# Layout of the DRAM scratch that stacks query and key halves, its loads and semaphore counts, and the schedule slots of the feature-map preparation

A Trainium2 kernel in raw Bass, reviewed for correctness before it was run.

## The reference

~~~python
import numpy as np
import jax
import jax.numpy as jnp
def _softmax(x, axis=-1):
    return jax.nn.softmax(x, axis=axis)
def _gelu(x):
    return jax.nn.gelu(x, approximate=True)
def _silu(x):
    return jax.nn.silu(x)
def _sigmoid(x):
    return jax.nn.sigmoid(x)
def _layernorm(x, axis=-1, eps=1e-05):
    m = jnp.mean(x, axis=axis, keepdims=True)
    v = jnp.var(x, axis=axis, keepdims=True)
    return (x - m) / jnp.sqrt(v + eps)
def _scatter_add(tgt, idx, src, axis=0):
    return tgt.at[idx].add(src)
def _segment_sum(src, seg, n):
    return jax.ops.segment_sum(src, seg, n)
kernel_name = 'mk_decoder_preln_d1_seqx_r4_d85932'
def setup_inputs(seed: int=0):
    np.random.seed(seed)
    _w = jnp.asarray
    def _rec_inputs():
        import jax
        import jax.numpy as jnp
        _rk = jax.random.key(seed)
        x = 0.0002417 + 0.9998 * jax.random.normal(jax.random.fold_in(_rk, 1), (4, 512, 256), jnp.float32)
        _lenS = 512 - jax.random.randint(jax.random.fold_in(_rk, 7), (4,), 0, max(1, 512 // 4) + 1, jnp.int32)
        _lenS2 = 64 - jax.random.randint(jax.random.fold_in(_rk, 8), (4,), 0, max(1, 64 // 4) + 1, jnp.int32)
        _ctx_1024P = jax.random.normal(jax.random.fold_in(_rk, 11), (4, 16, 256), jnp.float32)
        _ctx_1024c = jax.random.dirichlet(jax.random.fold_in(_rk, 511), 0.3 * jnp.ones((16,), jnp.float32), (4, 64))
        _ctx_1024t = jnp.einsum('bsk,bkd->bsd', _ctx_1024c, _ctx_1024P)
        _ctx_1024t = _ctx_1024t * jax.lax.rsqrt(jnp.mean(jnp.square(_ctx_1024t)) + 1e-12) * 0.953939
        ctx_1024 = 7.22013e-05 + 1.00017 * (_ctx_1024t + 0.3 * jax.random.normal(jax.random.fold_in(_rk, 611), (4, 64, 256), jnp.float32))
        return (x, ctx_1024)
    x, ctx_1024 = _rec_inputs()
    def _L0_attn_setup():
        import jax, jax.numpy as jnp
        import numpy as np
        KEY_DIM = 16
        key = jax.random.key(seed)
        k1, k2, k3, k4, k5 = jax.random.split(key, 5)
        B, N, D, H, KD, VD = (2, 512, 256, 16, 16, 64)
        return {'x': jax.random.normal(k1, (B, N, D), dtype=jnp.float32), 'query_proj': jax.random.normal(k2, (H, KD, D), dtype=jnp.float32) * 0.02, 'key_proj': jax.random.normal(k3, (H, KD, D), dtype=jnp.float32) * 0.02, 'value_proj': jax.random.normal(k4, (H, VD, D), dtype=jnp.float32) * 0.02, 'output_proj': jax.random.normal(k5, (D, H, VD), dtype=jnp.float32) * 0.02}
    _L0_attn_all = _L0_attn_setup()
    _L0_attn_in = {k: v for k, v in _L0_attn_all.items() if k in ('query_proj', 'key_proj', 'value_proj', 'output_proj')}
    del _L0_attn_all
    def _L0_xattn_setup():
        import jax, jax.numpy as jnp
        import numpy as np
        EMBED = 256
        HEADS = 16
        HEAD_DIM = EMBED // HEADS
        EXP_DIM = 2 * HEAD_DIM
        def _feature_map(x, fm_w, fm_b):
            z = jnp.einsum('nshd,ed->nshe', x, fm_w) + fm_b
            return jnp.concatenate([jnp.exp(z), jnp.exp(-z)], axis=-1)
        key = jax.random.key(seed)
        ks = jax.random.split(key, 7)
        N, S = (4, 512)
        values = jax.random.normal(ks[0], (N, S, EMBED), dtype=jnp.float32)
        keys_ = jax.random.normal(ks[1], (N, S, EMBED), dtype=jnp.float32)
        query = jax.random.normal(ks[2], (N, S, EMBED), dtype=jnp.float32)
        fm_w = jnp.eye(HEAD_DIM, dtype=jnp.float32) + 0.02 * jax.random.normal(ks[3], (HEAD_DIM, HEAD_DIM), dtype=jnp.float32)
        fm_b = 0.02 * jax.random.normal(ks[4], (HEAD_DIM,), dtype=jnp.float32)
        fc_w = jax.random.normal(ks[5], (EMBED, HEADS * EXP_DIM), dtype=jnp.float32) * (1.0 / np.sqrt(HEADS * EXP_DIM))
        fc_b = jnp.zeros((EMBED,), dtype=jnp.float32)
        return {'values': values, 'keys': keys_, 'query': query, 'fm_w': fm_w, 'fm_b': fm_b, 'fc_w': fc_w, 'fc_b': fc_b}
    _L0_xattn_all = _L0_xattn_setup()
    _L0_xattn_in = {k: v for k, v in _L0_xattn_all.items() if k in ('fm_w', 'fm_b', 'fc_w', 'fc_b')}
    del _L0_xattn_all
    def _L0_ffn_setup():
        import jax, jax.numpy as jnp
        import numpy as np
        DIM = 256
        def _reference_tuple_inner(x, W_r, W_k, W_v, mu_r, mu_k):
            B, T, C = x.shape
            x_prev = jnp.concatenate([jnp.zeros((B, 1, C), x.dtype), x[:, :-1, :]], axis=1)
            xr = mu_r * x + (1.0 - mu_r) * x_prev
            xk = mu_k * x + (1.0 - mu_k) * x_prev
            r = jax.nn.sigmoid(jnp.einsum('btc,dc->btd', xr, W_r))
            k = jnp.einsum('btc,dc->btd', xk, W_k)
            k_act = jnp.square(jax.nn.relu(k))
            out = r * jnp.einsum('btc,dc->btd', k_act, W_v)
            new_state = x[:, -1, :]
            return (out, new_state)
        key = jax.random.key(seed)
        ks = jax.random.split(key, 6)
        B, T, C = (8, 512, DIM)
        x = jax.random.normal(ks[0], (B, T, C), dtype=jnp.float32)
        s = 1.0 / np.sqrt(C)
        W_r = jax.random.uniform(ks[1], (C, C), jnp.float32, -s, s)
        W_k = jax.random.uniform(ks[2], (C, C), jnp.float32, -s, s)
        W_v = jax.random.uniform(ks[3], (C, C), jnp.float32, -s, s)
        mu_r = jax.random.uniform(ks[4], (C,), jnp.float32)
        mu_k = jax.random.uniform(ks[5], (C,), jnp.float32)
        return {'x': x, 'W_r': W_r, 'W_k': W_k, 'W_v': W_v, 'mu_r': mu_r, 'mu_k': mu_k}
    _L0_ffn_all = _L0_ffn_setup()
    _L0_ffn_in = {k: v for k, v in _L0_ffn_all.items() if k in ('W_r', 'W_k', 'W_v', 'mu_r', 'mu_k')}
    del _L0_ffn_all
    return {'x': x, 'ctx_1024': ctx_1024, 'L0_attn_query_proj': _L0_attn_in['query_proj'], 'L0_attn_key_proj': _L0_attn_in['key_proj'], 'L0_attn_value_proj': _L0_attn_in['value_proj'], 'L0_attn_output_proj': _L0_attn_in['output_proj'], 'L0_xattn_fm_w': _L0_xattn_in['fm_w'], 'L0_xattn_fm_b': _L0_xattn_in['fm_b'], 'L0_xattn_fc_w': _L0_xattn_in['fc_w'], 'L0_xattn_fc_b': _L0_xattn_in['fc_b'], 'L0_ffn_W_r': _L0_ffn_in['W_r'], 'L0_ffn_W_k': _L0_ffn_in['W_k'], 'L0_ffn_W_v': _L0_ffn_in['W_v'], 'L0_ffn_mu_r': _L0_ffn_in['mu_r'], 'L0_ffn_mu_k': _L0_ffn_in['mu_k']}
def reference(x, ctx_1024, L0_attn_query_proj, L0_attn_key_proj, L0_attn_value_proj, L0_attn_output_proj, L0_xattn_fm_w, L0_xattn_fm_b, L0_xattn_fc_w, L0_xattn_fc_b, L0_ffn_W_r, L0_ffn_W_k, L0_ffn_W_v, L0_ffn_mu_r, L0_ffn_mu_k):
    import jax
    import jax.numpy as jnp
    def _L0_attn_ref(x, query_proj, key_proj, value_proj, output_proj):
        import jax, jax.numpy as jnp
        import numpy as np
        KEY_DIM = 16
        q = jnp.einsum('bnd,hkd->bnhk', x, query_proj)
        k = jnp.einsum('bnd,hkd->bnhk', x, key_proj)
        v = jnp.einsum('bnd,hvd->bnhv', x, value_proj)
        sim = jnp.einsum('bnkh,bmhk->bnhm', q, k)
        scale = jnp.asarray(1.0 / np.sqrt(KEY_DIM), dtype=sim.dtype)
        attn = jax.nn.softmax(sim * scale, axis=1)
        o = jnp.einsum('bnhm,bmhv->bnhv', attn, v)
        return jnp.einsum('bnhv,dhv->bnd', o, output_proj)
    def _L0_xattn_ref(values, keys, query, fm_w, fm_b, fc_w, fc_b):
        import jax, jax.numpy as jnp
        import numpy as np
        EMBED = 256
        HEADS = 16
        HEAD_DIM = EMBED // HEADS
        EXP_DIM = 2 * HEAD_DIM
        def _feature_map(x, fm_w, fm_b):
            z = jnp.einsum('nshd,ed->nshe', x, fm_w) + fm_b
            return jnp.concatenate([jnp.exp(z), jnp.exp(-z)], axis=-1)
        N, S, _ = query.shape
        v = values.reshape(N, -1, HEADS, HEAD_DIM)
        k = keys.reshape(N, -1, HEADS, HEAD_DIM)
        q = query.reshape(N, -1, HEADS, HEAD_DIM)
        v, k, q = (_feature_map(x, fm_w, fm_b) for x in (v, k, q))
        scores = jnp.einsum('nqhd,nkhd->nhqk', q, k) / jnp.sqrt(jnp.float32(EMBED))
        attn = jax.nn.softmax(scores, axis=-1)
        out = jnp.einsum('nhql,nlhd->nqhd', attn, v)
        out = out.reshape(N, S, HEADS * EXP_DIM)
        return out @ fc_w.T + fc_b
    def _L0_ffn_ref(x, W_r, W_k, W_v, mu_r, mu_k):
        import jax, jax.numpy as jnp
        import numpy as np
        DIM = 256
        def _reference_tuple_inner(x, W_r, W_k, W_v, mu_r, mu_k):
            B, T, C = x.shape
            x_prev = jnp.concatenate([jnp.zeros((B, 1, C), x.dtype), x[:, :-1, :]], axis=1)
            xr = mu_r * x + (1.0 - mu_r) * x_prev
            xk = mu_k * x + (1.0 - mu_k) * x_prev
            r = jax.nn.sigmoid(jnp.einsum('btc,dc->btd', xr, W_r))
            k = jnp.einsum('btc,dc->btd', xk, W_k)
            k_act = jnp.square(jax.nn.relu(k))
            out = r * jnp.einsum('btc,dc->btd', k_act, W_v)
            new_state = x[:, -1, :]
            return (out, new_state)
        return _reference_tuple_inner(x, W_r, W_k, W_v, mu_r, mu_k)[0]
    x = x + _L0_attn_ref(_layernorm(x, axis=-1), L0_attn_query_proj, L0_attn_key_proj, L0_attn_value_proj, L0_attn_output_proj)
    x = x + _L0_xattn_ref(ctx_1024, ctx_1024, _layernorm(x, axis=-1), L0_xattn_fm_w, L0_xattn_fm_b, L0_xattn_fc_w, L0_xattn_fc_b)
    x = x + _L0_ffn_ref(_layernorm(x, axis=-1), L0_ffn_W_r, L0_ffn_W_k, L0_ffn_W_v, L0_ffn_mu_r, L0_ffn_mu_k)
    return x
_drawn_inputs = setup_inputs
def setup_inputs(seed=0):
    import zlib
    import numpy as np
    out = dict(_drawn_inputs(seed))
    spreads = {'L0_xattn_fc_b': (0.0, 0.747)}
    factors = {'L0_attn_query_proj': 8.0,
     'L0_attn_key_proj': 8.0,
     'L0_attn_value_proj': 7.287,
     'L0_attn_output_proj': 7.612,
     'L0_ffn_W_r': 8.0,
     'L0_ffn_W_k': 5.746,
     'L0_ffn_W_v': 5.421,
     'L0_ffn_mu_r': 8.0,
     'L0_ffn_mu_k': 8.0}
    for name, (base, spread) in spreads.items():
        noise = np.random.default_rng([zlib.crc32(name.encode()), seed]).standard_normal(out[name].shape)
        drawn = base * np.exp(spread * noise) if base else spread * noise
        out[name] = jnp.asarray(drawn.astype(out[name].dtype))
    for name, factor in factors.items():
        out[name] = (out[name] * factor).astype(out[name].dtype)
    return out
~~~

## The kernel before

This version passed the check below.

Parts that the change does not touch are left out, as marked.

~~~python
from contextlib import ExitStack
import concourse.bass as bass
from concourse import mybir
F32 = mybir.dt.float32
F32R = mybir.dt.float32r
ALU = mybir.AluOpType
ACT = mybir.ActivationFunctionType
AX_X = mybir.AxisListType.X
P = 128
B, N, D = 4, 512, 256
H, KD, VD = 16, 16, 64
L, FE = 64, 32
EPS = 1e-5
DC = D // P
NT = N // P
NP = H // 2
HALF = N // 2
QUADS = B * NP * 2
TILES = 4 * QUADS
BATCH = 256
S_BANKS, AV_BANKS, MISC_BANKS = 4, 1, 3
E_RING = 12
X_RING = 3
STACK = 4
V_ON_DVE = (1, 3)
X_TILES = 4
BANKED = {"first", "t1", "qk", "v", "op", "t2", "kv", "kf", "z", "xs", "pt", "pv", "fc", "t3", "fr", "fk", "fv"}
PLAN = [
# ... lines 29 to 115 left out
LAST = [
# ... lines 117 to 176 left out
DEFER = [
# ... lines 178 to 192 left out
FIRST = [
    ("warm", (0, 2), dict(pe=-1187)),
    ("warm", (1, 2), dict(pe=-1349)),
    ("warm", (2, 2), dict(pe=-823)),
    ("ln1", (0,), dict(dve=-1673, pool=-1674, do=-1613)),
    ("ln1", (1,), dict(dve=-1626, pool=-1626, do=-1460)),
    ("cut", ("first",), dict(act=-1586, dve=-1583)),
    ("cut", ("qk",), dict(act=-910, dve=-907)),
    ("t1", (0,), dict(dve=-965, pe=-855, act=-966)),
    ("t1", (1,), dict(pe=-705, act=-699, dve=-727)),
    ("first", (0,), dict(pe=-282, act=-235, dve=-282)),
    ("first", (1,), dict(pe=-126, act=-128, dve=-77)),
    ("qk", (0, 0), dict(dve=-620, sp=-615, pe=-617, act=-561)),
    ("qk", (0, 1), dict(pe=-376, act=-368, dve=-413, sp=-375)),
    ("cut", ("v0",), dict(act=-576, dve=-579)),
    ("cut", ("v1",), dict(act=-312, pool=-311)),
    ("ld", (1,), dict(sp=-111)),
    ("load", ("o",), dict(sp=-1334)),
    ("ld", (2,), dict(sp=17)),
    ("load", ("x1",), dict(sp=-1)),
    ("load", ("fc",), dict(sp=-355)),
    ("load", ("rest",), dict(sp=-2172)),
    ("load", ("feat",), dict(sp=-822)),
    ("v", (0, 0), dict(pe=27, act=24)),
    ("v", (0, 1), dict(pe=14, dve=23)),
    ("v", (0, 2), dict(pe=-5, act=-24)),
    ("v", (0, 3), dict(pe=15, dve=31)),
]
ONCE = [
    ("cut", ("o",), dict(act=-195, pool=-202)),
    ("cut", ("fc",), dict(act=267, pool=262)),
    ("feat", (), dict(dve=-190, act=-192)),
    ("kf", (0,), dict(pe=57, act=73)),
    ("kf", (1,), dict(pe=163, act=165)),
    ("warm", (3, 1), dict(pe=1751)),
    ("warm", (4, 1), dict(pe=2626)),
    ("warm", (5, 1), dict(pe=1912)),
    ("warm", (6, 1), dict(pe=2680)),
    ("warm", (7, 1), dict(pe=1530)),
    ("warm", (8, 1), dict(pe=1811)),
]
ATTENTION = dict(scores=12, weigh=42, max=(11, 12), exp=(17, 17, 18, 18), rsum=27, scale=22, ot_hi=39, ot_lo=44)
def orders():
    rows = []
    for name, args, at in FIRST + ONCE:
        rows.append((name, 0, args, at))
    for name, args, at in LAST:
        rows.append((name, B - 1, args, {eng: B * BATCH + slot for eng, slot in at.items()}))
    for name, args, at in DEFER:
        rows.append((name, B - 2, args, {eng: B * BATCH + slot for eng, slot in at.items()}))
    deferred = {(name, args) for name, args, _ in DEFER}
    for name, off, args, at in PLAN:
        for b in range(B):
            r = b - off
            if 0 <= r < B and not (b == B - 2 and (name, args) in deferred):
                rows.append((name, b, args, {eng: r * BATCH + slot for eng, slot in at.items()}))
    out = {eng: [] for eng in ("pe", "act", "dve", "pool", "sp")}
    for q in range(QUADS):
        at, a = 16 * q, ATTENTION
        out["pe"] += [(at + a["scores"], "scores", 0, (q,)), (at + a["weigh"], "weigh", 0, (q,))]
        out["dve"] += [(at + a["max"][i], "max", 0, (q, i)) for i in range(2)]
        out["act"] += [(at + a["exp"][k], "exp", 0, (q, k)) for k in range(4)]
# ... lines 255 to 259 left out
    for name, b, args, at in rows:
        for eng, slot in at.items():
            if eng == "do":
                out["dve"].append((slot, name + "_do", b, args))
            else:
                out[eng].append((slot, name, b, args))
    return {eng: sorted(units, key=lambda u: u[0]) for eng, units in out.items()}
# ... lines 267 to 270 left out
def bank_uses(order):
    uses, had = {}, [0] * (MISC_BANKS + S_BANKS)
    n, scored = 0, 0
    for _, name, b, args in order:
        if name == "scores":
            scored = args[0] + 1
        if name in BANKED:
            ring = MISC_BANKS if 0 < scored < QUADS else MISC_BANKS + S_BANKS
            for unit in bank_units(name, b, args):
                uses[unit] = (n % ring, had[n % ring])
# ... lines 281 to 287 left out
def build(nc, x, ctx_t, wqk, wv, wo, fm_t, fm_b, wfc, fc_b, wffn, mu, ident, sign, signs, wfirst, out):
# ... lines 289 to 291 left out
    with ExitStack() as ctx:
        def sb(name, shape, dt=F32):
            return ctx.enter_context(nc.sbuf_tensor(name, shape, dt))
        def sem(name):
            return ctx.enter_context(nc.semaphore(name))
        x_sb = sb("x_sb", [P, X_RING * NT, D])
        wqk_hi, wqk_lo = sb("wqk_hi", [P, DC, 2 * H * KD], F32R), sb("wqk_lo", [P, DC, 2 * H * KD], F32R)
        wv_hi, wv_lo = sb("wv_hi", [P, DC, H * VD], F32R), sb("wv_lo", [P, DC, H * VD], F32R)
        wo_hi, wo_lo = sb("wo_hi", [P, NP, D], F32R), sb("wo_lo", [P, NP, D], F32R)
        wfc_hi, wfc_lo = sb("wfc_hi", [P, 4, D], F32R), sb("wfc_lo", [P, 4, D], F32R)
        wffn_sb = sb("wffn_sb", [P, 3, DC, D])
        fm_sb = sb("fm_sb", [P, 2, 4, 2, KD])
        fm_hi, fm_lo = sb("fm_hi", [P, 2, P], F32R), sb("fm_lo", [P, 2, P], F32R)
        fmb = sb("fmb", [P, 1])
# ... lines 306 to 318 left out
        qkt_hi, qkt_lo = sb("qkt_hi", [P, N], F32R), sb("qkt_lo", [P, N], F32R)
        q_st, k_st = sb("q_st", [P, STACK, N], F32R), sb("k_st", [P, STACK, N], F32R)
        v_sb = sb("v_sb", [P, NT, H, VD])
        e_sb = sb("e_sb", [P, E_RING, N])
        nmax = sb("nmax", [P, 8])
        esum = sb("esum", [P, 4, 4])
        rsum = sb("rsum", [P, 4, 4])
        ot_hi, ot_lo = sb("ot_hi", [P, 4, N], F32R), sb("ot_lo", [P, 4, N], F32R)
        kf = sb("kf", [P, 4, B, 2, L])
        kblk = sb("kblk", [P, 4, 2, L])
        vblk = sb("vblk", [P, NP, 2 * FE])
        xt2_hi, xt2_lo = sb("xt2_hi", [P, DC, HALF], F32R), sb("xt2_lo", [P, DC, HALF], F32R)
        qf = sb("qf", [P, 4, HALF])
        sx = sb("sx", [P, X_TILES, 512])
        xmax = sb("xmax", [P, 4, 8])
        xsum = sb("xsum", [P, 4, 8])
        xrec = sb("xrec", [P, 4, 8])
        pt_sb = sb("pt_sb", [P, NP, HALF])
        oxt_hi, oxt_lo = sb("oxt_hi", [P, 4, HALF], F32R), sb("oxt_lo", [P, 4, HALF], F32R)
        xt3 = sb("xt3", [P, DC, 1 + N])
        mix_r, mix_k = sb("mix_r", [P, DC, HALF]), sb("mix_k", [P, DC, HALF])
        gate = sb("gate", [P, 2, D])
        kact = sb("kact", [P, DC, HALF])
        wqk_raw = qf[:, :, :].rearrange("p g n -> p (g n)").rearrange("p (c n) -> p c n", c=DC)
        wfc_raw = qf
        wv_raw = pt_sb[:, :, :].rearrange("p g n -> p (g n)").rearrange("p (c n) -> p c n", c=DC)
        wo_raw = v_sb[:, :, H // 2:, :].rearrange("p t h v -> p t (h v)")
        as_raw = "p (t i) n -> p t (i n)"
        first_raw, first_hi_w, first_lo_w = (mix_k[:, :, :].rearrange("p c n -> p (c n)").rearrange("p (o w) -> p o w", o=2),
                                             oxt_hi[:, 0:2, :], oxt_lo[:, 0:2, :])
        ctx_sb = mix_r
        s_pair = [ctx.enter_context(nc.psum_tensor(f"s_pair{i}", [P, 2, 512], F32)) for i in range(S_BANKS // 2)]
        av_bank = [ctx.enter_context(nc.psum_tensor(f"av_bank{i}", [P, 512], F32)) for i in range(AV_BANKS)]
        m_bank = [ctx.enter_context(nc.psum_tensor(f"m_bank{i}", [P, 512], F32)) for i in range(MISC_BANKS)]
        m_bank += [s_pair[i // 2][:, i % 2, :] for i in range(S_BANKS)]
        q_parts = nc.dram_tensor("q_parts", (2, 8, 2, KD, N), F32, kind="Internal").ap()
        k_parts = nc.dram_tensor("k_parts", (2, 8, KD, 2, N), F32, kind="Internal").ap()
        x_in, x_half_in = [sem(f"x_in{b}") for b in range(B)], sem("x_half_in")
        wqk_in, wv_in, wo_in, wfc_in, id_in = (sem(f"{n}_in") for n in ("wqk", "wv", "wo", "wfc", "id"))
        fm_zero, fm_in, ctx_in, post_in = sem("fm_zero"), sem("fm_in"), sem("ctx_in"), sem("post_in")
        stack_in = [[sem(f"{o}_stack_in{i}") for i in range(STACK)] for o in "qk"]
        stack_out = [[sem(f"{o}_parts_out{c}") for c in range(2)] for o in "qk"]
        res_out = [sem(f"res_out{i}") for i in range(2)]
        filled = [sem(f"filled{i}") for i in range(MISC_BANKS + S_BANKS)]
        emptied = [sem(f"emptied{i}") for i in range(MISC_BANKS + S_BANKS)]
        consts_set, zeros_set, fm_ready, fm_cut = sem("consts_set"), sem("zeros_set"), sem("fm_ready"), sem("fm_cut")
        cut_hi = {w: sem(f"{w}_hi_cut") for w in ("first", "qk", "v0", "v1", "fc", "o")}
        cut_lo = {w: sem(f"{w}_lo_cut") for w in ("first", "qk", "v0", "v1", "fc", "o")}
        signs_in, first_in, first_hi = sem("signs_in"), sem("first_in"), sem("first_hi")
        var_ready = [sem("var_ready1"), sem("var_ready23")]
        rstd_ready = [sem("rstd_ready1"), sem("rstd_ready23")]
        xn_ready = [sem("xn_ready1"), sem("xn_ready23")]
        dve_chain, pool_chain = sem("dve_chain"), sem("pool_chain")
        xt_hi_ready, qk_hi_ready = sem("xt_hi_ready"), sem("qk_hi_ready")
        scores_ready, nmax_ready, exp_ready = sem("scores_ready"), sem("nmax_ready"), sem("exp_ready")
        rsum_ready, v_scaled, av_done = sem("rsum_ready"), sem("v_scaled"), sem("av_done")
        ot_hi_ready, ot_ready = sem("ot_hi_ready"), sem("ot_ready")
        bias_added, kblk_ready = sem("bias_added"), sem("kblk_ready")
        xt2_hi_ready, oxt_hi_ready = sem("xt2_hi_ready"), sem("oxt_hi_ready")
        xexp_ready, xrec_ready, xp_ready = sem("xexp_ready"), sem("xrec_ready"), sem("xp_ready")
        mix_ready, relu_ready, kact_ready, res_ready = (sem("mix_ready"), sem("relu_ready"),
                                                        sem("kact_ready"), sem("res_ready"))
        block = ctx.enter_context(nc.Block())
        def bank(unit):
            return m_bank[uses[unit][0]]
        def wait_filled(eng, unit):
            i, before = uses[unit]
# ... lines 386 to 402 left out
        def apply_norm(eng, k, b, half):
            i = k > 1
            count = 2 * b + half if k == 1 else 4 * b + 2 * (k - 2) + half
            eng.wait_ge(rstd_ready[i], count + 1)
            if k == 1 and count:
                pb, ph = (b, 0) if half else (b - 1, 1)
                wait_filled(eng, ("t1", pb, (ph,)))
            elif k > 1 and count:
                pk, pb, ph = (k, b, 0) if half else (2, b, 1) if k == 3 else (3, b - 1, 1)
                wait_filled(eng, (f"t{pk}", pb, (ph,)))
            for t2 in range(2):
# ... lines 414 to 416 left out
            ins.then_inc(xn_ready[i], 1)
        def stacked(n):
            return n // STACK + (n % STACK != 0)
        def x_tile(n):
            return e_sb[:, n % 8, :] if n >= 8 * (B - 1) else sx[:, n % X_TILES, :]
        def x_at(b, half):
            return b % X_RING * NT + 2 * half
        @block.sync
        def _(sp):
# ... lines 426 to 430 left out
            sp.dma_start(first_raw, wfirst).then_inc(first_in, 16)
            sp.dma_start(wqk_raw, wqk).then_inc(wqk_in, 16)
            sp.dma_start(signs_sb[:], signs).then_inc(signs_in, 16)
            sp.dma_start(wv_raw, wv).then_inc(wv_in, 16)
            def load(b, what):
                if what == "o":
                    sp.dma_start(wo_raw, wo.rearrange(as_raw, i=2)).then_inc(wo_in, 16)
                elif what == "fc":
                    sp.wait_ge(cut_lo["qk"], 1)
                    sp.dma_start(wfc_raw[:], wfc).then_inc(wfc_in, 16)
                elif what == "feat":
                    sp.dma_start(ctx_sb[:], ctx_t).then_inc(ctx_in, 16)
                    sp.dma_start(sign_sb[:], sign).then_inc(fm_in, 16)
                    sp.dma_start(fmb[:, :], bass.AP(fm_b.tensor, 0, [[0, 8], [1, KD], [1, 1]])).then_inc(fm_in, 16)
                    sp.wait_ge(fm_zero, 1)
                    for h in range(8):
                        sp.dma_start(fm_sb[h * KD:(h + 1) * KD, h // 4, h % 4, :, :],
                                     bass.AP(fm_t.tensor, 0, [[KD, KD], [0, 2], [1, KD]])).then_inc(fm_in, 16)
                elif what == "x1":
                    sp.dma_start(x_sb[:, NT:2 * NT, :], xv[:, NT:2 * NT, :]).then_inc(x_in[1], 16)
                else:
                    for n in range(2, X_RING):
                        sp.dma_start(x_sb[:, n * NT:(n + 1) * NT, :], xv[:, n * NT:(n + 1) * NT, :]).then_inc(x_in[n], 16)
                    sp.dma_start(fcb[:], fc_b.partition_broadcast(P)).then_inc(post_in, 16)
                    sp.dma_start(mu_sb[:], mu).then_inc(post_in, 16)
                    sp.dma_start(wffn_sb[:], wffn).then_inc(post_in, 16)
            def qk(b, c, o):
                wait_emptied(sp, ("qk", b, (c, o)))
                if b:
                    for i in range(STACK):
                        sp.wait_ge(stack_in[o][i], (16, 32)[o] * stacked((b - 1) * NP + 4 * c + i))
                for part in range(2):
                    src = parts_of(b, c, o)[part].bitcast(F32)
                    dst = q_parts[c, :, part] if o == 0 else k_parts[c, :, :, part]
                    sp.dma_start(dst, src).then_inc(stack_out[o][c], 16)
            def ld(b, p):
                n = b * NP + p
                c, h = p // 4, 2 * (p % 4)
                q_rows = bass.AP(q_parts.tensor, q_parts[c, h].offset, [[N, P // 2], [0, 2], [1, N]])
                sp.wait_ge(stack_out[0][c], 32 * (b + 1))
                if n >= STACK:
                    sp.wait_ge(scores_ready, 4 * (n - STACK + 1))
                sp.dma_start(q_st[:, n % STACK, :].bitcast(F32), q_rows).then_inc(stack_in[0][n % STACK], 16)
                sp.wait_ge(stack_out[1][c], 32 * (b + 1))
                for i in range(2):
                    k_rows = bass.AP(k_parts.tensor, k_parts[c, h + i].offset, [[0, 2], [N, 2 * KD], [1, N]])
                    sp.dma_start(k_st[64 * i:64 * i + 64, n % STACK, :].bitcast(F32), k_rows)\
                      .then_inc(stack_in[1][n % STACK], 16)
            def fv(b, half):
                sp.wait_ge(res_ready, 2 * b + half + 1)
                t, at = b * NT + 2 * half, x_at(b, half)
                sp.dma_start(out.rearrange("(t p) d -> p t d", p=P)[:, t:t + 2, :],
                             x_sb[:, at:at + 2, :]).then_inc(res_out[half], 16)
            def x_load(b):
                if b >= X_RING:
                    for half in range(2):
                        sp.wait_ge(res_out[half], 16 * (b - X_RING + 1))
                    sp.dma_start(x_sb[:, x_at(b, 0):x_at(b, 0) + NT, :], xv[:, b * NT:(b + 1) * NT, :])\
                      .then_inc(x_in[b], 16)
            parts = {"load": load, "feat": lambda b: None, "x_load": x_load, "qk": qk, "ld": ld, "fv": fv}
            for _, name, b, args in order["sp"]:
                parts[name](b, *args)
            for half in range(2):
                sp.wait_ge(res_out[half], 16 * B)
        @block.tensor
        def _(pe):
            def matmul3(dst, a_hi, a_lo, b_hi, b_lo, first, last):
                pe.matmul(dst, a_hi, b_hi, start=first, stop=False)
                pe.matmul(dst, a_lo, b_hi, start=False, stop=False)
                return pe.matmul(dst, a_hi, b_lo, start=False, stop=last)
            def warm(b, at, count):
                if at < 3:
                    pe.wait_ge(zeros_set, 1)
                else:
                    pe.wait_ge(ot_ready, QUADS // 2)
                cols = 512 if at < 3 else 256
                for _ in range(count):
                    pe.matmul(av_bank[0][:, 0:cols], id_sb[:, :] if at >= 3 else vblk[:, 0:2, :].rearrange("p a b -> p (a b)"),
                              wffn_sb[:, 0, 0, 0:cols] if at >= 3 else vblk[:, :, :].rearrange("p a b -> p (a b)"),
                              start=True, stop=True)
            def first(b, o):
                unit = ("first", b, (o,))
                wait_bank(pe, unit)
                for half in range(2):
                    wait_emptied(pe, ("t1", b, (half,)))
                pe.wait_ge(cut_lo["first"], 1)
                for d in range(DC):
                    mm = matmul3(bank(unit)[:, :], first_hi_w[:, o, d * P:(d + 1) * P], first_lo_w[:, o, d * P:(d + 1) * P],
                                 xt_hi[:, d, :], xt_lo[:, d, :], d == 0, d == DC - 1)
                mm.then_inc(filled[uses[unit][0]], 1)
            def scores(_, q):
                n = q // 2
                if q % 2 == 0:
                    if n == 0:
                        for o in range(2):
                            wait_emptied(pe, ("first", 0, (o,)))
                    else:
                        pe.wait_ge(stack_in[0][n % STACK], 16 * stacked(n))
                        pe.wait_ge(stack_in[1][n % STACK], 32 * stacked(n))
                for i in range(2):
                    if q:
                        pe.wait_ge(exp_ready, 4 * (q - 1) + 2 * i + 2)
                    m = 2 * (q % 2) + i
                    for par in range(2):
                        if q == 0 and used_before[2 * i + par]:
                            pe.wait_ge(emptied[MISC_BANKS + 2 * i + par], used_before[2 * i + par])
                        at = slice(64 * par, 64 * par + 64)
                        mm = pe.matmul(s_pair[i][:, par, :], k_st[at, n % STACK, m * P:(m + 1) * P],
                                       q_st[at, n % STACK, :], start=True, stop=True)
                    mm.then_inc(scores_ready, 1)
            def weigh(_, q):
                n, p = q // 2, (q // 2) % NP
                if q % 2 == 0 and n >= AV_BANKS:
                    pe.wait_ge(ot_ready, n - AV_BANKS + 1)
                pe.wait_ge(v_scaled, q + 1)
                for i in range(2):
                    m = 2 * (q % 2) + i
                    for par in range(2):
                        mm = pe.matmul(av_bank[n % AV_BANKS][64 * par:64 * par + 64, :], v_sb[:, m, 2 * p + par, :],
                                       e_sb[:, (4 * q + 2 * i + par) % E_RING, :], start=(m == 0), stop=(m == NT - 1))
                    mm.then_inc(av_done, 1)
            def transposed(k):
                def t(b, half):
                    unit = (f"t{k}", b, (half,))
                    wait_bank(pe, unit)
                    i = k > 1
                    count = 2 * b + half if k == 1 else 4 * b + 2 * (k - 2) + half
                    pe.wait_ge(xn_ready[i], count + 1)
                    if unit == ("t1", 0, (0,)):
# ... lines 560 to 589 left out
            def op(b, hh, tt):
                unit = ("op", b, (hh, tt))
                wait_bank(pe, unit)
                pe.wait_ge(ot_ready, b * NP + 4 * hh + 4)
                if b == 0 and hh == 0:
                    pe.wait_ge(cut_lo["o"], 1)
# ... lines 596 to 717 left out
        def _(act):
# ... lines 719 to 734 left out
            def first(b, o):
                unit = ("first", b, (o,))
                wait_filled(act, unit)
                act.wait_ge(signs_in, 16)
                st = (q_st, k_st)[o]
                act.activation(st[:, 0, :], bank(unit)[:, :], ACT.Identity, scale=signs_sb[:, o, 0:1]).then_inc(first_hi, 1)
            def cut(b, which):
                if which == "first":
                    act.wait_ge(first_in, 16)
                    for o in range(2):
                        ins = act.activation(first_hi_w[:, o, :], first_raw[:, o, :], ACT.Copy, scale=(KD ** -0.5, 1.0)[o])
                    ins.then_inc(cut_hi[which], 1)
                elif which == "qk":
                    act.wait_ge(wqk_in, 16)
                    act.activation(wqk_hi[:, :, 0:D], wqk_raw[:, :, 0:D], ACT.Copy, scale=KD ** -0.5)
                    act.activation(wqk_hi[:, :, D:], wqk_raw[:, :, D:], ACT.Copy).then_inc(cut_hi[which], 1)
                elif which in ("v0", "v1"):
# ... lines 752 to 754 left out
                elif which == "fc":
                    act.wait_ge(wfc_in, 16)
                    act.activation(wfc_hi[:, :, :], wfc_raw[:, :, :], ACT.Copy).then_inc(cut_hi[which], 1)
                else:
                    act.wait_ge(wo_in, 16)
                    act.activation(wo_hi[:, :, :].rearrange(as_raw, i=2), wo_raw, ACT.Copy).then_inc(cut_hi[which], 1)
            def feat(b):
                act.wait_ge(fm_ready, 1)
                act.activation(fm_hi[:, :, :], fm_sb[:, :, :, :, :].rearrange("p g h s e -> p g (h s e)"), ACT.Copy)\
# ... lines 764 to 772 left out
            def qk(b, c, o):
# ... lines 774 to 776 left out
                if n >= 2:
                    before = n - 1 if n > 2 else 0
                    act.wait_ge(stack_out[before % 2][before // 2 % 2], 32 * (before // 4 + 1))
                act.activation(parts_of(b, c, o)[0], bank(unit)[:, :], ACT.Copy).then_inc(qk_hi_ready, 1)
            def v(b, hh, m):
                if m not in V_ON_DVE:
# ... lines 783 to 786 left out
                    if b:
                        act.wait_ge(av_done, NT * ((b - 1) * NP + 4 * hh + 4))
                    act.activation(v_sb[:, m, 8 * hh:8 * hh + 8, :],
                                   bank(unit)[:, :].rearrange("p (h v) -> p h v", h=8), ACT.Copy)\
# ... lines 791 to 800 left out
            def t2(b, half):
                unit = ("t2", b, (half,))
                wait_filled(act, unit)
                if (b, half) != (0, 0):
                    pb, ph = (b, 0) if half else (b - 1, 1)
                    wait_filled(act, ("z", pb, (ph, 1)))
                act.activation(xt2_hi[:, :, :], bank(unit)[:, :].rearrange("p (c n) -> p c n", c=DC), ACT.Copy)\
                   .then_inc(xt2_hi_ready, 1)
            def z(b, half, r):
                unit = ("z", b, (half, r))
                wait_filled(act, unit)
                if (b, half) != (0, 0):
                    pb, ph = (b, 0) if half else (b - 1, 1)
                    for rows in range(2):
                        wait_filled(act, ("xs", pb, (2 * ph + 1, rows)))
                else:
                    act.wait_ge(cut_lo["fc"], 1)
                act.activation(qf[:, :, :].rearrange("p (g r) n -> p r g n", r=2)[:, r], bank(unit)[:, :].rearrange("p (g n) -> p g n", g=2),
# ... lines 819 to 823 left out
            def pt(b, t, gg):
                unit = ("pt", b, (t, gg))
                wait_filled(act, unit)
                if (b, t) >= (0, 2):
                    pb, ph = (b, 0) if t >= 2 else (b - 1, 1)
                    wait_filled(act, ("pv", pb, (ph, gg)))
                elif b == 0:
# ... lines 831 to 835 left out
            def pv(b, half, gg):
                unit = ("pv", b, (half, gg))
                wait_filled(act, unit)
                if (b, half) != (0, 0):
                    pb, ph = (b, 0) if half else (b - 1, 1)
                    wait_filled(act, ("fc", pb, (ph,)))
                act.activation(oxt_hi[:, 2 * gg:2 * gg + 2, :], bank(unit)[:, :].rearrange("p (i n) -> p i n", i=2),
# ... lines 843 to 859 left out
            def fk(b, half):
                unit = ("fk", b, (half,))
                wait_filled(act, unit)
                if (b, half) != (0, 0):
                    pb, ph = (b, 0) if half else (b - 1, 1)
                    wait_filled(act, ("fv", pb, (ph,)))
                act.activation(kact[:, :, :], bank(unit)[:, :].rearrange("p (c n) -> p c n", c=DC), ACT.Relu)\
                   .then_inc(emptied[uses[unit][0]], 1)
            parts = {"first": first, "cut": cut, "feat": feat, "t1": t1, "qk": qk, "v": v, "kf": kf_, "t2": t2, "z": z, "xs": xs, "pt": pt,
                     "pv": pv, "t3": t3, "fr": fr, "fk": fk, "exp": exponential, "ot_hi": ot_high}
            for _, name, b, args in order["act"]:
                parts[name](b, *args)
        @block.vector
        def _(dve):
# ... lines 874 to 893 left out
            def first(b, o):
                unit = ("first", b, (o,))
                dve.wait_ge(first_hi, o + 1)
                st = (q_st, k_st)[o]
                dve.scalar_tensor_tensor(out=st[:, 0, :], in0=bank(unit)[:, :], scalar=signs_sb[:, o, 1:2],
                                         in1=st[:, 0, :].bitcast(F32), op0=ALU.mult, op1=ALU.subtract)\
                   .then_inc(emptied[uses[unit][0]], 1)
            def cut(b, which):
                dve.wait_ge(cut_hi[which], 1)
                if which == "first":
                    for o in range(2):
                        ins = dve.scalar_tensor_tensor(out=first_lo_w[:, o, :], in0=first_raw[:, o, :],
                                                       scalar=(KD ** -0.5, 1.0)[o],
                                                       in1=first_hi_w[:, o, :].bitcast(F32),
                                                       op0=ALU.mult, op1=ALU.subtract)
                    ins.then_inc(cut_lo[which], 1)
                elif which == "qk":
                    dve.scalar_tensor_tensor(out=wqk_lo[:, :, 0:D], in0=wqk_raw[:, :, 0:D], scalar=KD ** -0.5,
                                             in1=wqk_hi[:, :, 0:D].bitcast(F32), op0=ALU.mult, op1=ALU.subtract)
                    dve.tensor_tensor(wqk_lo[:, :, D:], wqk_raw[:, :, D:], wqk_hi[:, :, D:].bitcast(F32),
                                      ALU.subtract).then_inc(cut_lo[which], 1)
                else:
                    dve.tensor_tensor(wv_lo[:, :, 0:512], wv_raw[:, :, 0:512], wv_hi[:, :, 0:512].bitcast(F32),
                                      ALU.subtract).then_inc(cut_lo[which], 1)
            def norm_stats(k):
                def ln(b, half):
                    i = k > 1
                    count = 2 * b + half if k == 1 else 4 * b + 2 * (k - 2) + half
                    if k == 1:
                        dve.wait_ge(x_half_in if (b, half) == (0, 1) else x_in[b], 16)
                    elif k == 2:
                        wait_emptied(dve, ("op", b, (1, half)))
                    else:
                        wait_emptied(dve, ("fc", b, (half,)))
                    if count >= 2:
# ... lines 929 to 954 left out
            def v(b, hh, m):
                if m in V_ON_DVE:
# ... lines 957 to 960 left out
                    if b:
                        dve.wait_ge(av_done, NT * ((b - 1) * NP + 4 * hh + 4))
                    dve.tensor_copy(v_sb[:, m, 8 * hh:8 * hh + 8, :],
                                    bank(unit)[:, :].rearrange("p (h v) -> p h v", h=8))\
                       .then_inc(emptied[uses[unit][0]], 1)
            def op(b, hh, tt):
# ... lines 967 to 971 left out
                dve.tensor_tensor(x_sb[:, at:at + 2, :], bank(unit)[:, :].rearrange("p (t d) -> p t d", t=2),
                                  x_sb[:, at:at + 2, :], ALU.add).then_inc(emptied[uses[unit][0]], 1)
            def feat(b):
                dve.wait_ge(fm_in, 16 * 10)
                dve.tensor_scalar(fm_sb[:, :, :, 1, :].rearrange("p g h e -> p (g h) e"),
# ... lines 977 to 992 left out
            def kv(b):
                unit = ("kv", b, ())
                wait_filled(dve, unit)
                if b:
                    wait_filled(dve, ("xs", b - 1, (NT - 1, 0)))
                    wait_filled(dve, ("xs", b - 1, (NT - 1, 1)))
                else:
                    dve.wait_ge(consts_set, 1)
                for h in range(4):
# ... lines 1002 to 1012 left out
            def xs(b, t, gg):
                unit = ("xs", b, (t, gg))
                wait_filled(dve, unit)
                n = 8 * b + 2 * t + gg
                src = bank(unit)[:, :].rearrange("p (h l) -> p h l", h=8)
                link(dve.tensor_reduce(xmax[:, n % 4, :], src, AX_X, ALU.max, negate=True))
                if X_TILES <= n < 8 * (B - 1):
                    pb, r = (n - X_TILES) // 8, (n - X_TILES) % 8
                    wait_filled(dve, ("pt", pb, (r // 2, r % 2)))
                dve.tensor_tensor(x_tile(n).rearrange("p (h l) -> p h l", h=8), src,
                                  xmax[:, n % 4, :].unsqueeze(2).broadcast_to([P, 8, L]), ALU.add)\
                   .then_inc(emptied[uses[unit][0]], 1)
            def xn_(b, t, gg):
# ... lines 1026 to 1039 left out
            def mix(b, half):
# ... lines 1041 to 1044 left out
                if n:
                    pb, ph = (b, 0) if half else (b - 1, 1)
                    wait_filled(dve, ("fr", pb, (ph,)))
                    wait_filled(dve, ("fk", pb, (ph,)))
# ... lines 1049 to 1074 left out
            parts = {"first": first, "cut": cut, "ln1": norm_stats(1), "ln2": norm_stats(2), "ln3": norm_stats(3),
                     "ln1_do": apply_on_vector(1), "ln2_do": apply_on_vector(2), "ln3_do": apply_on_vector(3), "t1": t1,
                     "t2": t2, "pv": pv, "max": maxima, "rsum": row_sums, "ot_lo": ot_low,
                     "qk": qk, "v": v, "op": op, "feat": feat, "kv": kv, "xs": xs, "xn": xn_, "fc": fc,
                     "mix": mix, "fk": fk, "fv": fv}
            for _, name, b, args in order["dve"]:
                parts[name](b, *args)
        @block.gpsimd
        def _(pool):
# ... lines 1084 to 1088 left out
            def cut(b, which):
# ... lines 1090 to 1093 left out
                elif which == "fc":
                    pool.tensor_tensor(wfc_lo[:, :, :], wfc_raw[:, :, :], wfc_hi[:, :, :].bitcast(F32),
                                       ALU.subtract).then_inc(cut_lo[which], 1)
                else:
                    pool.tensor_tensor(wo_lo[:, :, :].rearrange(as_raw, i=2), wo_raw,
                                       wo_hi[:, :, :].bitcast(F32).rearrange(as_raw, i=2), ALU.subtract)\
                        .then_inc(cut_lo[which], 1)
            def scale_values(_, q):
                p, m = (q // 2) % NP, 2 * (q % 2)
                pool.wait_ge(rsum_ready, q + 1)
                if p % 4 == 0:
                    for i in range(2):
                        wait_emptied(pool, ("v", q // (2 * NP), (p // 4, m + i)))
                pool.tensor_tensor(v_sb[:, m:m + 2, 2 * p:2 * p + 2, :], v_sb[:, m:m + 2, 2 * p:2 * p + 2, :],
                                   rsum[:, q % 4, :].rearrange("p (m h) -> p m h", m=2).unsqueeze(3)
                                   .broadcast_to([P, 2, 2, VD]), ALU.mult).then_inc(v_scaled, 1)
            def norm_apply(k):
                def ln(b, half):
                    i = k > 1
                    count = 2 * b + half if k == 1 else 4 * b + 2 * (k - 2) + half
                    pool.wait_ge(var_ready[i], count + 1)
                    pool.tensor_tensor(rstd[i][:, count % 2, :], veps[i][:, count % 2, :], power[:, :], ALU.pow).then_inc(rstd_ready[i], 1)
                    if not on_vector(k, b):
                        apply_norm(pool, k, b, half)
                    if k == 2:
# ... lines 1119 to 1122 left out
                        pool.tensor_tensor(x_sb[:, at:at + 2, :], x_sb[:, at:at + 2, :],
                                           fcb[:, :].unsqueeze(1).broadcast_to([P, 2, D]), ALU.add)\
                            .then_inc(bias_added, 1)
                return ln
            def xn_(b, t, gg):
                n = 8 * b + 2 * t + gg
                pool.wait_ge(xrec_ready, n + 1)
                sx3 = x_tile(n).rearrange("p (h l) -> p h l", h=8)
                pool.tensor_tensor(sx3, sx3, xrec[:, n % 4, :].unsqueeze(2).broadcast_to([P, 8, L]), ALU.mult)\
                    .then_inc(xp_ready, 1)
            def fk(b, half):
# ... lines 1134 to 1140 left out
def kernel(x, ctx_1024, L0_attn_query_proj, L0_attn_key_proj, L0_attn_value_proj, L0_attn_output_proj,
# ... lines 1142 to 1146 left out
    def rows(a, c):
        return np.ascontiguousarray(np.reshape(a, (c, P, -1)).transpose(1, 0, 2))
    wq = np.asarray(L0_attn_query_proj).transpose(2, 1, 0).reshape(D, H * KD)
    wk = np.asarray(L0_attn_key_proj).transpose(2, 0, 1).reshape(D, H * KD)
    wfc = np.asarray(L0_xattn_fc_w).T.reshape(2, 2, 2, 2, FE, D).transpose(2, 0, 1, 3, 4, 5).reshape(H * FE, D)
    arrays = {
# ... lines 1153 to 1164 left out
        "wfirst": np.ascontiguousarray(np.stack([rows(np.tile(w.reshape(D, H, 1, KD)[:, 0:2], (1, 1, 4, 1)).reshape(D, P), DC)
# ... lines 1166 to 1168 left out
        "sign": np.tile(np.repeat(np.array([1.0, -1.0], np.float32), KD), 4).reshape(P, 1),
    }
    nc = bacc.Bacc("TRN2", target_bir_lowering=False, num_devices=1, dynamic_dma_scratch_size=4096)
    aps = {k: nc.dram_tensor(f"in_{k}", a.shape, mybir.dt.from_np(a.dtype), kind="ExternalInput").ap()
           for k, a in arrays.items()}
    aps["out"] = nc.dram_tensor("out", (B * N, D), F32, kind="ExternalOutput").ap()
# ... lines 1175 to 1178 left out
~~~

## The change

The change stores the high and low halves of the projected queries and keys in DRAM so that one pair of heads can be read back as 128 consecutive key rows. Key rows are written twice, through a broadcast source, so each stacked key tile arrives with one DMA instead of two, and the semaphore thresholds shrink to match. The feature-map preparation also moves out of the start-up phase to slots shortly before its first consumer, so that it no longer delays the first scores.

~~~diff
--- before.py
+++ after.py
@@ -220,9 +220,9 @@
 ]
 ONCE = [
     ("cut", ("o",), dict(act=-195, pool=-202)),
     ("cut", ("fc",), dict(act=267, pool=262)),
-    ("feat", (), dict(dve=-190, act=-192)),
+    ("feat", (), dict(dve=20, act=30)),
     ("kf", (0,), dict(pe=57, act=73)),
     ("kf", (1,), dict(pe=163, act=165)),
     ("warm", (3, 1), dict(pe=1751)),
     ("warm", (4, 1), dict(pe=2626)),
@@ -350,10 +350,10 @@
         s_pair = [ctx.enter_context(nc.psum_tensor(f"s_pair{i}", [P, 2, 512], F32)) for i in range(S_BANKS // 2)]
         av_bank = [ctx.enter_context(nc.psum_tensor(f"av_bank{i}", [P, 512], F32)) for i in range(AV_BANKS)]
         m_bank = [ctx.enter_context(nc.psum_tensor(f"m_bank{i}", [P, 512], F32)) for i in range(MISC_BANKS)]
         m_bank += [s_pair[i // 2][:, i % 2, :] for i in range(S_BANKS)]
-        q_parts = nc.dram_tensor("q_parts", (2, 8, 2, KD, N), F32, kind="Internal").ap()
-        k_parts = nc.dram_tensor("k_parts", (2, 8, KD, 2, N), F32, kind="Internal").ap()
+        q_parts = nc.dram_tensor("q_parts", (2, 8, KD, 2, N), F32, kind="Internal").ap()
+        k_parts = nc.dram_tensor("k_parts", (2, 8, KD, 2, 2, N), F32, kind="Internal").ap()
         x_in, x_half_in = [sem(f"x_in{b}") for b in range(B)], sem("x_half_in")
         wqk_in, wv_in, wo_in, wfc_in, id_in = (sem(f"{n}_in") for n in ("wqk", "wv", "wo", "wfc", "id"))
         fm_zero, fm_in, ctx_in, post_in = sem("fm_zero"), sem("fm_in"), sem("ctx_in"), sem("post_in")
         stack_in = [[sem(f"{o}_stack_in{i}") for i in range(STACK)] for o in "qk"]
@@ -457,12 +457,16 @@
             def qk(b, c, o):
                 wait_emptied(sp, ("qk", b, (c, o)))
                 if b:
                     for i in range(STACK):
-                        sp.wait_ge(stack_in[o][i], (16, 32)[o] * stacked((b - 1) * NP + 4 * c + i))
+                        sp.wait_ge(stack_in[o][i], 16 * stacked((b - 1) * NP + 4 * c + i))
                 for part in range(2):
                     src = parts_of(b, c, o)[part].bitcast(F32)
-                    dst = q_parts[c, :, part] if o == 0 else k_parts[c, :, :, part]
+                    if o == 0:
+                        dst = q_parts[c, :, :, part].rearrange("h k n -> (h k) n")
+                    else:
+                        dst = k_parts[c, :, :, :, part].rearrange("h k r n -> (h k) r n")
+                        src = src.unsqueeze(1).broadcast_to([P, 2, N])
                     sp.dma_start(dst, src).then_inc(stack_out[o][c], 16)
             def ld(b, p):
                 n = b * NP + p
                 c, h = p // 4, 2 * (p % 4)
@@ -471,12 +475,10 @@
                 if n >= STACK:
                     sp.wait_ge(scores_ready, 4 * (n - STACK + 1))
                 sp.dma_start(q_st[:, n % STACK, :].bitcast(F32), q_rows).then_inc(stack_in[0][n % STACK], 16)
                 sp.wait_ge(stack_out[1][c], 32 * (b + 1))
-                for i in range(2):
-                    k_rows = bass.AP(k_parts.tensor, k_parts[c, h + i].offset, [[0, 2], [N, 2 * KD], [1, N]])
-                    sp.dma_start(k_st[64 * i:64 * i + 64, n % STACK, :].bitcast(F32), k_rows)\
-                      .then_inc(stack_in[1][n % STACK], 16)
+                k_rows = k_parts[c, h:h + 2].rearrange("h k r p n -> (h k r p) n")
+                sp.dma_start(k_st[:, n % STACK, :].bitcast(F32), k_rows).then_inc(stack_in[1][n % STACK], 16)
             def fv(b, half):
                 sp.wait_ge(res_ready, 2 * b + half + 1)
                 t, at = b * NT + 2 * half, x_at(b, half)
                 sp.dma_start(out.rearrange("(t p) d -> p t d", p=P)[:, t:t + 2, :],
@@ -525,9 +527,9 @@
                         for o in range(2):
                             wait_emptied(pe, ("first", 0, (o,)))
                     else:
                         pe.wait_ge(stack_in[0][n % STACK], 16 * stacked(n))
-                        pe.wait_ge(stack_in[1][n % STACK], 32 * stacked(n))
+                        pe.wait_ge(stack_in[1][n % STACK], 16 * stacked(n))
                 for i in range(2):
                     if q:
                         pe.wait_ge(exp_ready, 4 * (q - 1) + 2 * i + 2)
                     m = 2 * (q % 2) + i
~~~

## The check

The check is the build for the chip, then a run in the instruction-level simulator with its race detector on. The run must end, and the outputs must be finite and agree with the reference within bounds. The ways it can end:

A. it passes
B. a data race: two accesses to the same memory (SBUF, PSUM or DRAM) that nothing orders, a PSUM bank conflict among them
C. a semaphore race: a wait that different increments can meet, or an increment or clear that is not ordered with a wait and can change what the wait sees
D. deadlock or hang: instructions wait on each other for ever, whether the build finds the cycle, the simulator stops, or the run times out
E. NaN or inf turns up in an output or on the way
F. wrong values: finite, but they differ from the reference by more than the check allows
G. a read of memory that was never written or still holds another tile's data, or an access out of bounds
H. the build refuses the kernel: no space, an operand or instruction that the hardware rules do not allow, or a check of the builder such as low-precision accumulation
I. the chip stops the program with an error

## The review, before the run

**Stacking layout (numerics).**
- `scores` contracts 64 partitions per head, so query and key rows must pair as all four hi/lo products for each k.
- `q_rows` is unchanged: 64 rows, each repeated twice. On the new `(2, 8, KD, 2, N)` shape, query partition = 64·head + 4k + 2·part + repeat.
- `k_rows = k_parts[c, h:h + 2].rearrange("h k r p n -> (h k r p) n")` gives 64·head + 4k + 2r + part.
- Query part therefore meets key r, and query repeat meets key part. All four products appear once for each k, as before. Only the summation order changes.
- Pair 0 of batch 0 does not go through DRAM. `first` fills slot 0 of both stacks in its own consistent layout.

**Shapes and build rules.**
- For the query destination, h steps 32N and k steps 2N, and 16·2N = 32N, so `(h k)` merges to 128 rows.
- For the key destination, h steps 64N and k steps 4N, which also merges. The AP becomes [4N,128],[2N,2],[1,N], matching the `[P, 2, N]` source.
- The same kind of strided merge is already built in `fm_sb[:, :, :, 1, :].rearrange("p g h e -> p (g h) e")`.
- A zero step stands on the source only. The DMA page of the Trainium skill allows a source to repeat; the restriction is on destinations.
- The two parts write interleaved but disjoint rows, and each destination element is named once.
- `parts_of(...)[0]` already pairs with `bank(unit)[:, :]`, so it is `[P, 512]` and `unsqueeze(1)` fits.

**Semaphore counts.**
- `stack_out[o][c]` still gets two DMAs of 16 per batch, matching `32 * (b + 1)` in `ld` and in ACT `qk`.
- `stack_in[1][slot]` now gets 16 per load. Both visible waits, in `scores` and in SP `qk`, became `16 * stacked(...)`.
- `stacked(8)` is 2, for loads n=4 and n=8 into slot 0. `stacked(0)` is 0, because `first` fills that slot. Both are right.
- One load per slot is in flight at a time. The load for n waits `scores_ready >= 4 * (n - STACK + 1)`, which follows PE's own wait on load n-4. No threshold is met by a mixture of increments.

**Reuse while in flight.**
- Overwriting `q_parts[c]` or `k_parts[c]` in batch b waits for all four loads of that c from batch b-1.
- The parts buffer is released only after both stores, through `stack_out`.
- `k_st` is overwritten after the `scores_ready` wait, which stands before the query DMA and so covers the key DMA too.

**Feature-map move: the least trusted place.**
- The ACT half waits `fm_ready` from DVE. The DVE body is partly hidden, but it most likely also waits for ACT's high cut before it forms `fm_lo`.
- DVE would then stop at slot 20 until ACT reaches slot 30. That deadlocks if an ACT unit before 30 needs a DVE unit after 20.
- The visible ACT units there are `exp` of quad 0 (17, 18) and `v (0, 0)` (24).
- The exps need `max` at DVE 11 and 12, which come earlier.
- `v (0, 0)` needs PE slot 27, behind `scores` 0, `v (0, 1)` and `v (0, 3)`.
- The visible banked PE units before the first scores are two t1, two qk, two first and `v (0, 2)`: seven units on seven banks. The next three, on the ring of three, take banks 1, 2 and 0.
- Those banks were last held by t1(1), qk(0,0) and t1(0), all emptied long before slot 20. So PE 27 does not wait for `v (0, 1)` at DVE 23 or `v (0, 3)` at DVE 31.
- Quad 0's scores wait on S banks emptied by ACT -24, DVE -77 and earlier units.
- A hidden `PLAN` unit of batch 0 between PE slots 12 and 27 would shift the ring and could close the cycle. That is unlikely but not excluded.

**Consumers of the feature map.** `kf` at PE 57 and ACT 73 still follows DVE 20 and ACT 30. `fm_in` counts sign, fmb and eight blocks, which equals 16·10. `fm_sb`, `fm_hi` and `fm_lo` are not shared with other data, so nothing reads them in the delay. No visible buffer depended on the earlier handshake for its order.

Chances: A 80, B 4, C 2, D 7, E 1, F 2, G 1, H 3, I 0.

Forecast: A

## The result

The version passed the check. It also gave the right result on a Trainium2 chip.

## Which parts matter

Each of these was run through the same check:

- the change without its part at lines 461 to 464 (from `sp.wait_ge(stack_in[o][i], (16, 32)[o] * stacked((b - 1) * NP + 4 * c `) of the kernel before: was refused by the build ("AssertionError: in_.size() = 65536, out.size() = 8192 in_.shape = (128, 512), out.shape = (8, 2, 512) /   line 1173, in kernel: build(nc, **aps) /   line 424, in build: @block.sync")
- the change without its part at lines 475 to 478 (from `for i in range(2):`) of the kernel before: failed with a semaphore race ("SemaphoreRace: PE (I-515) waits for semaphore $119 k_stack_in1 >= 16, which can be met by SP (I-87) (incremented it to 16) and also by SP (I-88) (incremented it to 32): on hardware the wait may pass after either.")
- the change without its part at lines 529 to 529 (from `pe.wait_ge(stack_in[1][n % STACK], 32 * stacked(n))`) of the kernel before: deadlocked ("DeadlockException: Deadlock detected! / simulate(): machine quiescent with 26 timeline(s) still parked — deadlock: /   core 0 I-101: parked on SemWait { wait: SyncWait { sync_type: semaphore, id: 137, ant_name: Some("emptied2"), wait_mode: sem_ge_imm, wait_value: Some(3), wait_reg: None }, receive_overhead_ns: 0 }")

## Why

**Key loads and their counts.** Each key load is now one DMA, `.then_inc(stack_in[1][n % STACK], 16)`. The two visible waits on that semaphore became `16 * stacked(...)`. These three edits belong together; two runs show this for the load and the PE wait.

Leaving out the single-DMA load kept two DMAs of 16 per slot against a wait of 16. The tool reported `PE (I-515) waits for semaphore $119 k_stack_in1 >= 16`, which either DMA can meet. For slot 1, 16 means `stacked(n)` = 1, so this is pair n = 1. PE could then read `k_st` while half of it was still arriving. That run would also read the new rows with the old pattern, but the race came first.

Leaving out the PE edit kept `32 * stacked(n)` against 16 per load.
- On PE, `scores` for q = 2 (n = 1) waits for 32 before its matmuls increment `scores_ready`.
- On SP, the load for n = 5 is the next to increment slot 1. It first waits `scores_ready` for 4·(5−4+1) = 8.
- Pair 0 gives only 4, so PE waits for SP's later DMA and SP waits for PE's later matmuls.

The run deadlocked. The one printed line parks on `emptied2` ≥ 3, not on this wait. That it lies downstream is reasoned from the counts.

**DRAM layout.** Without the store hunk the build refused a source of `(128, 512)` against `(8, 2, 512)`. On the new shape, the old `q_parts[c, :, part]` indexes `KD` with `part` and leaves 8·2·512 = 8192 elements. The new `q_parts[c, :, :, part].rearrange("h k n -> (h k) n")` restores 128 rows, because h steps 16·2N.

The values hold because both sides order rows by k first. `q_rows` puts queries at 64·head + 4k + 2·part + repeat. `"h k r p n -> (h k r p) n"` puts keys at 64·head + 4k + 2r + part. For each k, the four partitions pair every query part with every key part. Had the query scratch kept `(2, KD)` order within a head, partitions would pair different k and the scores would be wrong (not run).

**Reuse of the scratch.** SP `qk` in batch b waits for the loads of batch b−1, now with `16 * stacked((b - 1) * NP + 4 * c + i)`. The run without the store hunk stopped in the build, so it says nothing about a stale 32 here. By count, for b = 1, c = 1, i = 1 and o = 1, it would ask slot 1 for 64. Loads n = 1, 5 and 9 give 48. The fourth, n = 13, waits for `stack_out[1][1]` to reach 64, which needs this very store, so SP would hang (not run). Each visible `stack_out` wait asks for 32 per batch, the full total of two stores, so neither store alone can meet it.

**Reuse of `k_st`.** `sp.wait_ge(scores_ready, 4 * (n - STACK + 1))` stands before both loads and orders them after the matmuls that read the slot.

**Feature-map slots.** `feat` at DVE 20 and ACT 30 still precedes `kf` at ACT 73. That the new order does not lock is shown by the whole version's pass and its chip run. No run isolates this move, and parts of `feat` and of the schedule are omitted above.

## On a chip

The version also gave the right result on a Trainium2 chip, so the open point is how far that run generalises: no number of runs and no timings are shown. The DMA page of the Trainium skill says a DMA's engines finish independently and that only the full count means all data has landed. The visible waits on the stack loads and stores ask for full totals, which rests on the code.

## The review in hindsight

The forecast was right. The deciding step was the count under "Semaphore counts": "`stack_in[1][slot]` now gets 16 per load. Both visible waits, in `scores` and in SP `qk`, became `16 * stacked(...)`." The two runs with the load or the PE wait left out confirm that the load and the PE wait have to agree.

The layout step was equally sound. It wrote both partition formulas out and showed that all four products of each k appear once. Its merge argument for `(h k)` agrees with the passing build, and the refused build gives the source shape `(128, 512)` that the review had inferred.

The review gave most distrust to the feature-map slots and worked out the bank ring for the visible units: seven units, then banks 1, 2 and 0. It said plainly that a hidden `PLAN` unit could change this. The pass agrees with its conclusion, but no run tests that argument by itself. No real flaw shows in the steps that decided the forecast.

## What to carry to other kernels

When two DMAs of 16 into one buffer become one DMA of 16, change every wait that counts them on that semaphore together with it. Here the old pair of loads against the new wait was a semaphore race, and the old wait against the new load was a deadlock. When a scratch tensor's shape changes, recheck every index into it: an old subscript can fall on a different dimension, and the build may miss it when the sizes agree.
